# A change to a kernel

A Trainium2 kernel in Tile. Each change is traced through the code before it is run; then its result is given, and at the end why.

## The inputs

The reference program's inputs, by name, type and shape:

~~~text
x: float32 [4, 64, 256, 256]
L0_conv_c1_w: float32 [64, 64, 3, 3]
L0_conv_c1_b: float32 [64]
L0_conv_c2_w: float32 [128, 64]
L0_conv_c2_b: float32 [128]
L0_conv_sh_w: float32 [64, 1, 1, 3]
L0_conv_sh_b: float32 [64]
L0_conv_sv_w: float32 [64, 1, 3, 1]
L0_conv_sv_b: float32 [64]
L0_conv_gate_w: float32 [3, 64]
L0_conv_e0_w1: float32 [2, 64]
L0_conv_e0_b1: float32 [2]
L0_conv_e0_w2: float32 [2, 64]
L0_conv_e0_b2: float32 [2]
L0_conv_e0_w3: float32 [64, 2]
L0_conv_e0_b3: float32 [64]
L0_conv_e1_w1: float32 [4, 64]
L0_conv_e1_b1: float32 [4]
L0_conv_e1_w2: float32 [4, 64]
L0_conv_e1_b2: float32 [4]
L0_conv_e1_w3: float32 [64, 4]
L0_conv_e1_b3: float32 [64]
L0_conv_e2_w1: float32 [8, 64]
L0_conv_e2_b1: float32 [8]
L0_conv_e2_w2: float32 [8, 64]
L0_conv_e2_b2: float32 [8]
L0_conv_e2_w3: float32 [64, 8]
L0_conv_e2_b3: float32 [64]
L0_conv_proj_w: float32 [64, 64]
L0_conv_proj_b: float32 [64]
L1_conv_w1: float32 [64, 64, 3, 3]
L1_conv_b1: float32 [64]
L1_conv_gamma1: float32 [64]
L1_conv_beta1: float32 [64]
L1_conv_w2: float32 [64, 64, 3, 3]
L1_conv_b2: float32 [64]
L1_conv_gamma2: float32 [64]
L1_conv_beta2: float32 [64]
~~~

## The kernel

This version passes the check below.

~~~python
from collections import defaultdict
from contextlib import ExitStack
from itertools import zip_longest
import concourse.bass as bass
import concourse.tile as tile
from concourse import bass_isa, mybir
from concourse._compat import with_exitstack
F32 = mybir.dt.float32
F32R = mybir.dt.float32r
AF = mybir.ActivationFunctionType
ALU = mybir.AluOpType
AX = mybir.AxisListType
PSUM = bass.MemoryType.PSUM
DRAM = bass.MemoryType.DRAM
B, C, H, W = 4, 64, 256, 256
P = 128
NPAIR = H // 2
NSKEW = NPAIR + 1
PW = W + 2
GP = 2
GF = GP * W
NG = NPAIR // GP
NOCT = NG // 2
CG = 4
CPAIR = CG * GP
NCH = NG // CG
LOWS = (2, 4, 8)
NLOW = sum(LOWS)
GN_EPS = 1e-5
BN_EPS = 1e-5
KEEP = 14
QMAX = 127.0
ROUND = 12582912.0
@with_exitstack
def conv_preact_kernel(ctx: ExitStack, tc: tile.TileContext, io, col128, colset, col64):
    nc = tc.nc
    x_s = io["x"].rearrange("b c (two r) w -> b (c two) (r w)", two=2)
    out_v = io["out"].rearrange("b c (r two) w -> b two c r w", two=2)
    const = ctx.enter_context(tc.tile_pool(name="const", bufs=1))
    stat = ctx.enter_context(tc.tile_pool(name="stat", bufs=2))
    ring = ctx.enter_context(tc.tile_pool(name="ring", bufs=3))
    psum = ctx.enter_context(tc.tile_pool(name="psum", bufs=1, space=PSUM))
    dram = ctx.enter_context(tc.tile_pool(name="dram", bufs=1, space=DRAM))
    BANKS = {"c": 2, "a": 2, "p": 1, "k": 1, "o": 2}
    def bank(tag, name):
        return psum.tile([P, GP, W], F32, tag=tag, name=name, bufs=BANKS[tag])
    t1_d = [dram.tile([P, NPAIR, W], F32, name=f"t1_d{b}") for b in range(B)]
    y_d = [dram.tile([P, NPAIR, W], F32, name=f"y_d{b}") for b in range(B)]
    y_v = [t.rearrange("(slot c) (q half) w -> half slot c q w", slot=2, half=2) for t in y_d]
    h1_d = [dram.tile([P, NSKEW, W], F32, name=f"h1_d{b}") for b in range(B)]
    h2_d = [dram.tile([P, NPAIR, W], F32, name=f"h2_d{b}") for b in range(B)]
    def flat(t):
        return t.rearrange("p a b -> p (a b)")
    def chunk_in(name):
        return ring.tile([P, CPAIR + 2, PW], F32, tag="in", name=name)
    def dense_in(name, n):
        return flat(chunk_in(name))[:, 0 : n * W].rearrange("p (a b) -> p a b", b=W)
    layers = ExitStack()
    def split_tiles(pool, name):
        tiles = [
            [pool.tile([P, CPAIR + 1, PW], F32R, name=f"half_{name}{i}{j}", bufs=1) for j in range(2)]
            for i in range(2)
        ]
        for t in (*tiles[0], *tiles[1]):
            nc.gpsimd.memset(t.bitcast(F32)[:, :, 0 : PW : PW - 1], 0.0)
        return tiles
    halves = split_tiles(layers.enter_context(tc.tile_pool(name="halves1", bufs=1)), "1")
    work = layers.enter_context(tc.tile_pool(name="work", bufs=2))
    def chunk_out(name, tag, bufs):
        return work.tile([P, CPAIR, W], F32, tag=tag, name=name, bufs=bufs)
    low = work.tile([P, NG // 4, GF], F32, name="low", bufs=1)
    plan = defaultdict(list)
    def at(step, order, call, *args):
        plan[step, order].append((call, args))
    eps = const.tile([P, 1], F32, name="eps")
    nc.vector.memset(eps, GN_EPS)
    eps_bn = const.tile([P, 1], F32, name="eps_bn")
    nc.vector.memset(eps_bn, BN_EPS)
    ones = const.tile([P, P], F32, name="ones")
    nc.vector.memset(ones, 1.0)
    zeros = const.tile([P, PW], F32, name="zeros")
    nc.vector.memset(zeros, 0.0)
    m128 = const.tile([P, io["m128"].shape[1]], F32, name="m128")
    def c128(name):
        return m128[:, col128[name][0] : col128[name][1]]
    def conv_weights(w):
        return w.rearrange("p (k m o) -> p k m o", k=3, m=2)
    def column(name, n=1):
        return const.tile([P, n], F32, name=name)
    av = const.tile([P, 3, C], F32, name="av")
    sv_sum, sh_sum, sh_bias, tap_bias = (column(n) for n in ("sv_sum", "sh_sum", "sh_bias", "tap_bias"))
    end, ends = column("end", 2), column("ends", 2)
    outer = const.tile([P, W], F32, name="outer")
    wk = const.tile([P, 2, 2, 32], F32, name="wk")
    both = const.tile([P, P], F32, name="both")
    k_bias = column("k_bias")
    pw3 = const.tile([P, C], F32, name="pw3")
    pb3 = column("pb3", 3)
    wq = {n: const.tile([P, 6 * P], F32R, name=f"{n}_q") for n in ("w1", "w2")}
    w_scale = {n: column(f"scale_{n}") for n in ("w1", "w2")}
    sh = c128("sh")
    def weights():
        mset_t = chunk_out("mset", "o", 3)
        mset = flat(mset_t)[:, 0 : io["mset"].shape[1]]
        nc.sync.dma_start(mset, io["mset"])
        m64_t = chunk_out("m64", "o", 3)
        m64 = flat(m64_t)[0:C, 0 : io["m64"].shape[1]]
        nc.sync.dma_start(m64, io["m64"])
        def cset(name):
            return mset[:, colset[name][0] : colset[name][1]]
        def c64(name):
            return m64[:, col64[name][0] : col64[name][1]]
        nc.vector.tensor_tensor(flat(av), cset("c2_a"), cset("sv"), ALU.mult)
        nc.vector.tensor_reduce(sv_sum, c128("sv"), AX.X, ALU.add)
        nc.vector.tensor_reduce(sh_sum, sh, AX.X, ALU.add)
        nc.vector.tensor_scalar(sh_bias, sh_sum, c128("c2_ba"), c128("sh_b"), ALU.mult, ALU.add)
        nc.vector.tensor_scalar(tap_bias, sv_sum, sh_bias, c128("sv_b"), ALU.mult, ALU.add)
        for i in range(2):
            nc.vector.tensor_scalar(end[:, i : i + 1], sh[:, 2 * i : 2 * i + 1], c128("c2_ba"), None, ALU.mult)
        nc.vector.tensor_scalar(ends, end, sv_sum, None, ALU.mult)
        nc.vector.tensor_scalar(outer, zeros[:, 0:W], sh_bias, None, ALU.add)
        nc.vector.tensor_tensor(outer[:, 0 : W : W - 1], outer[:, 0 : W : W - 1], end, ALU.subtract)
        nc.vector.tensor_scalar(outer, outer, c128("sv_outer"), None, ALU.mult)
        nc.vector.memset(wk, 0.0)
        ps = bank("k", "ps_wk")
        nc.tensor.matmul(ps[:, 0, 0:NLOW], c64("c2_k"), c64("w2_t")[:, 0:NLOW], start=True, stop=True)
        for s in range(2):
            half = slice(s * C, s * C + C)
            for i in range(2):
                nc.vector.tensor_copy(wk[half, s, i, 16 * i : 16 * i + NLOW], ps[half, 0, 0:NLOW])
        nc.vector.memset(both, 0.0)
        ps = bank("p", "ps_kb")
        nc.tensor.matmul(ps[:, 0, 0:1], c64("w2_t"), c64("c2_bk"), start=True, stop=True)
        nc.vector.tensor_tensor(k_bias, ps[:, 0, 0:1], c128("e_b2"), ALU.add)
        ps = bank("o", "ps_pw3")
        nc.tensor.matmul(ps[:, 0, 0:C], c64("w3"), c64("proj_t")[:, 0:C], start=True, stop=True)
        nc.vector.tensor_copy(pw3, ps[:, 0, 0:C])
        ps = bank("o", "ps_pb3")
        nc.tensor.matmul(ps[:, 0, 0:3], c64("proj_t"), c64("b3"), start=True, stop=True)
        nc.vector.tensor_copy(pb3, ps[:, 0, 0:3])
        for name in ("w1", "w2"):
            w = cset(name)
            top = stat.tile([P, 1], F32, tag="s1", name=f"top_{name}")
            nc.vector.tensor_reduce(top, w, AX.X, ALU.max, apply_absolute_value=True)
            top_all = stat.tile([P, 1], F32, tag="s2", name=f"top_all_{name}")
            nc.gpsimd.partition_all_reduce(top_all, top, P, bass_isa.ReduceOp.max)
            scale = w_scale[name]
            nc.vector.tensor_scalar(scale, top_all, 1.0 / QMAX, None, ALU.mult)
            inv = stat.tile([P, 1], F32, tag="s3", name=f"inv_{name}")
            nc.vector.reciprocal(inv, scale)
            nc.vector.tensor_scalar(w, w, inv, ROUND, ALU.mult, ALU.add)
            nc.vector.tensor_scalar(w, w, ROUND, None, ALU.subtract)
            nc.vector.tensor_scalar(wq[name], w, QMAX, -QMAX, ALU.min, ALU.max)
    def combine(mv, n, avg, eps_t, out, name):
        mean = out[:, 0:1]
        ps = bank("k", f"ps_m_{name}")
        nc.tensor.matmul(ps[:, 0, 0:n], avg, mv[:, :, 0], start=True, stop=True)
        nc.vector.tensor_reduce(mean, ps[:, 0, 0:n], AX.X, ALU.add)
        nc.vector.tensor_scalar(mean, mean, 1.0 / n, None, ALU.mult)
        d = stat.tile([P, n], F32, tag="cd", name=f"d_{name}")
        nc.vector.tensor_scalar(d, mv[:, :, 0], mean, None, ALU.subtract)
        nc.vector.tensor_tensor(d, d, d, ALU.mult)
        nc.vector.tensor_tensor(d, d, mv[:, :, 1], ALU.add)
        ps = bank("p", f"ps_v_{name}")
        nc.tensor.matmul(ps[:, 0, 0:n], avg, d, start=True, stop=True)
        var = stat.tile([P, 1], F32, tag="cv", name=f"var_{name}")
        nc.vector.tensor_reduce(var, ps[:, 0, 0:n], AX.X, ALU.add)
        nc.scalar.activation(var, var, AF.Sqrt, bias=eps_t, scale=1.0 / n)
        nc.vector.reciprocal(out[:, 1:2], var)
    def group_norm(st, avg, out, name):
        mv = stat.tile([P, 1, 2], F32, tag="mv", name=f"mv_{name}")
        nc.vector.bn_aggr(mv[:, 0, :], flat(st))
        combine(mv, 1, avg, eps, out, name)
    def convolve(ps, w, tiles, i, n, matrices=(0, 1)):
        w = conv_weights(w)
        terms = [(kx, m, t) for m in matrices for kx in range(3) for t in tiles]
        for j, (kx, m, t) in enumerate(terms):
            nc.tensor.matmul(
                ps[:, 0:n, :],
                w[:, kx, m, :],
                t[:, i + m : i + m + n, kx : kx + W],
                start=(j == 0),
                stop=(j == len(terms) - 1),
            )
    def prepare(halves, y, k, a=0, e=CPAIR + 1):
        upper, lower = (t[:, a:e, 1 : 1 + W] for t in halves[k % 2])
        nc.scalar.activation(upper, y[:, a:e, :], AF.Copy)
        nc.vector.tensor_tensor(lower, y[:, a:e, :], upper.bitcast(F32), ALU.subtract)
    gn1, gn2, c1s, c1_bias = {}, {}, {}, {}
    bn1 = const.tile([P, B, 2], F32, name="bn1")
    bn2 = const.tile([P, B, 2], F32, name="bn2")
    st_x, x_in = {}, {}
    def stats_load(b, k, tag, bufs):
        x_in[b, k] = chunk_out(f"xs_in_{b}_{k}", tag, bufs)
        nc.sync.dma_start(flat(x_in[b, k]), x_s[b][:, k * CPAIR * W : (k + 1) * CPAIR * W])
    def stats_group(b, g):
        if g == 0:
            st_x[b] = stat.tile([P, NG, 6], F32, tag="st_x", name=f"st_x{b}")
        t = x_in[b, g // CG]
        i = g % CG * GP
        nc.vector.bn_stats(st_x[b][:, g, :], t[:, i : i + GP, :])
    def stats_end(b):
        own = stat.tile([P, 2], F32, tag="gx", name=f"gx_{b}")
        group_norm(st_x.pop(b), c128("avgx"), own, f"x{b}")
        gn1[b] = stat.tile([P, 2], F32, tag="gn1", name=f"gn1_{b}")
        ps = bank("k", f"ps_gx_{b}")
        nc.tensor.matmul(ps[:, 0, 0:2], c128("from_x"), own, start=True, stop=True)
        nc.vector.tensor_copy(gn1[b], ps[:, 0, 0:2])
        c1s[b] = stat.tile([P, 3, 3, C], F32, tag="c1s", name=f"c1s_{b}")
        nc.vector.tensor_scalar(
            c1s[b].rearrange("p a b c -> p (a b c)"), c128("c1"), gn1[b][:, 1:2], None, ALU.mult
        )
        for half in (slice(0, C), slice(C, P)):
            nc.vector.tensor_reduce(both[half, half], c1s[b][half].rearrange("p a b c -> p c (a b)"), AX.X, ALU.add)
        ps = bank("p", f"ps_cb_{b}")
        nc.tensor.matmul(ps[:, 0, 0:1], both, gn1[b][:, 0:1], start=True, stop=True)
        c1_bias[b] = stat.tile([P, 1], F32, tag="c1b", name=f"c1b_{b}")
        nc.vector.tensor_tensor(c1_bias[b], c128("c1_b"), ps[:, 0, 0:1], ALU.subtract)
    xs_of, hs, xss, k_sb, pooled, open_c, open_a = {}, {}, {}, {}, {}, {}, {}
    queued = mybir.DependencyInfo(mybir.DependencyClass.NoSync, mybir.DependencyReason.DATA)
    finished = mybir.DependencyInfo(mybir.DependencyClass.Sync, mybir.DependencyReason.DATA)
    tick = column("tick")
    phase, between, done = [], [], []
    def depend(ins, others, how):
        for i in others:
            tc.add_manual_dep(ins.ins, i.ins.name, how, reason="bank change")
    def divide(ins):
        if phase:
            last = phase.pop()
            depend(last, phase, queued)
            phase.clear()
            depend(ins, [last], queued)
            done[:] = [nc.gpsimd.memset(tick, 0.0)]
            depend(done[0], [last], finished)
        between[:] = [ins]
    def quarter(ps, out_half, in_half, w, rhs, at_out, **flags):
        o, i = (slice(h * C, h * C + C) for h in (out_half, in_half))
        ins = nc.tensor.matmul(ps[o, at_out[0] : at_out[1], :], w[i], rhs[i], **flags)
        if phase:
            depend(ins, phase[:1], queued)
        else:
            depend(ins, between, queued)
            depend(ins, done, finished)
        phase.append(ins)
    def rounds(*lists):
        for calls in zip_longest(*lists):
            for call in calls:
                if call:
                    quarter(*call[0], **call[1])
    def front_load(b, k):
        x = xs_of[b, k] = chunk_in(f"x_{b}_{k}")
        for half, slot, first in ((0, 1, 0), (0, 2, 1), (1, 0, -1), (1, 1, 2)):
            row, last = 2 * k * CPAIR + first, min(2 * (k + 1) * CPAIR, H - 1)
            if row < 0:
                row, slot = row + 4, slot + 2
            n = (last - row) // 4 + 1
            if slot == 0 or (half, slot) == (0, 1) or n > CG:
                n = min(n, CG + 1)
            else:
                n = min(n, CG)
            nc.sync.dma_start(
                x[half * C : half * C + C, slot : slot + 2 * n - 1 : 2, 1 : 1 + W],
                io["x"][b][:, row : row + 4 * n - 3 : 4, :],
            )
    def front_pad(b, k):
        x, mean = xs_of[b, k], gn1[b][:, 0:1]
        edges = zeros[:, 0 : 2 * CPAIR + 4].rearrange("p (a b) -> p a b", b=2)
        nc.gpsimd.tensor_scalar(x[:, :, 0 : PW : PW - 1], edges, mean, None, ALU.add)
        if k == 0:
            nc.gpsimd.tensor_scalar(x[C:P, 0, :], zeros[C:P], mean[C:P], None, ALU.add)
        if k == NCH - 1:
            nc.gpsimd.tensor_scalar(x[0:C, CPAIR + 1, :], zeros[0:C], mean[0:C], None, ALU.add)
    def conv_tile(b, n, t, in_half, first, last):
        ps, x = open_c[n, t], xs_of[b, n // 2]
        base = 4 * (n % 2) + 1
        if in_half == t:
            terms = ([(1, base), (2, base + 1)], [(0, base), (1, base + 1)])
        elif t == 0:
            terms = ([(0, base - 1)], [(2, base)])
        else:
            terms = ([(0, base + 1)], [(2, base + 2)])
        lists = []
        for out_half in range(2):
            calls = [(ky, kx, slot) for ky, slot in terms[out_half] for kx in range(3)]
            lists.append(
                [
                    (
                        (ps, out_half, in_half, c1s[b][:, ky, kx, :], x[:, slot : slot + 3 : 2, kx : kx + W], (0, GP)),
                        dict(start=(first and i == 0), stop=(last and i == len(calls) - 1)),
                    )
                    for i, (ky, kx, slot) in enumerate(calls)
                ]
            )
        return lists
    def front_conv_a(b, n):
        if n == 0:
            pooled[b] = stat.tile([P, NG], F32, tag="pooled", name=f"pooled_{b}")
        for t in range(2):
            open_c[n, t] = bank("c", f"ps_c_{b}_{n}_{t}")
        rounds(*conv_tile(b, n, 0, 0, True, False), *conv_tile(b, n, 1, 1, True, False))
    def front_conv_b(b, n):
        rounds(*conv_tile(b, n, 1, 0, False, True), *conv_tile(b, n, 0, 1, False, True))
        for t in range(2):
            h = hs[b, n, t] = work.tile([P, GP, W], F32, tag=f"h{t}", name=f"h_{b}_{n}_{t}", bufs=5)
            nc.scalar.activation(flat(h), flat(open_c.pop((n, t))), AF.Gelu, bias=c1_bias[b])
    def taps_lists(b, n, slot, in_half, first, last):
        ps = open_a[n, slot]
        own = [(hs[b, n, t], (0, GP), 0) for t in range(2)]
        above = [(hs[b, n - 1, 1], (0, 1), 1)] if n > 0 else []
        above += [(hs[b, n, 1], (1, 2), 0)]
        below = [(hs[b, n, 0], (0, 1), 1)]
        below += [(hs[b, n + 1, 0], (1, 2), 0)] if n < NOCT - 1 else []
        terms = {
            (0, 0): ([(1, [own[0]])], [(1, [own[1]])]),
            (0, 1): ([(2, [own[0]]), (0, above)], [(0, [own[0]]), (2, [own[1]])]),
            (1, 0): ([(0, [own[0]]), (2, [own[1]])], [(0, [own[1]]), (2, below)]),
            (1, 1): ([(1, [own[0]])], [(1, [own[1]])]),
        }[slot, in_half]
        lists = []
        for out_half in range(2):
            calls = [(tap, *piece) for tap, pieces in terms[out_half] for piece in pieces]
            lists.append(
                [
                    (
                        (ps, out_half, in_half, av[:, tap, :], h[:, q : q + to[1] - to[0], :], to),
                        dict(start=(first and i == 0), stop=(last and i == len(calls) - 1)),
                    )
                    for i, (tap, h, to, q) in enumerate(calls)
                ]
            )
        return lists
    def front_taps_a(b, n):
        for slot in range(2):
            open_a[n, slot] = bank("a", f"ps_a_{b}_{n}_{slot}")
        rounds(*taps_lists(b, n, 1, 0, True, False), *taps_lists(b, n, 0, 1, True, False))
    def front_taps_b(b, n):
        rounds(*taps_lists(b, n, 0, 0, False, True), *taps_lists(b, n, 1, 1, False, True))
        for slot in range(2):
            ps = open_a.pop((n, slot))
            t = work.tile([P, GP, W], F32, tag="t", name=f"t_{b}_{n}_{slot}")
            nc.scalar.activation(flat(t), flat(ps), AF.Identity, bias=tap_bias, scale=sh[:, 1:2])
            nc.vector.scalar_tensor_tensor(
                t[:, :, 1:W], ps[:, :, 0 : W - 1], sh[:, 0:1], t[:, :, 1:W], ALU.mult, ALU.add
            )
            nc.vector.scalar_tensor_tensor(
                t[:, :, 0 : W - 1], ps[:, :, 1:W], sh[:, 2:3], t[:, :, 0 : W - 1], ALU.mult, ALU.add
            )
            nc.vector.tensor_tensor(
                t[:, :, 0 : W : W - 1],
                t[:, :, 0 : W : W - 1],
                ends.unsqueeze(1).to_broadcast([P, GP, 2]),
                ALU.subtract,
            )
            if n == 0 and slot == 0:
                nc.vector.tensor_tensor(t[0:C, 0, :], t[0:C, 0, :], outer[0:C], ALU.subtract)
            if n == NOCT - 1 and slot == 1:
                nc.vector.tensor_tensor(t[C:P, 1, :], t[C:P, 1, :], outer[C:P], ALU.subtract)
            g = 2 * n + slot
            xss[b, g] = work.tile([P, GF], F32, tag="xs", name=f"xs_{b}_{g}", bufs=6)
            nc.scalar.activation(xss[b, g], flat(t), AF.Gelu, accum_out=pooled[b][:, g : g + 1])
    def front_k(b, j):
        ps = bank("k", f"ps_k_{b}_{j}")
        for t in range(2):
            for q in range(4):
                nc.tensor.matmul(
                    flat(ps)[32 * q : 32 * q + 32],
                    wk[:, q % 2, t, :],
                    flat(hs[b, 2 * j + q // 2, t]),
                    start=(t == 0),
                    stop=(t == 1),
                )
        k_sb[b, j] = work.tile([P, GF], F32, tag="k", name=f"k_{b}_{j}")
        nc.scalar.activation(k_sb[b, j], flat(ps), AF.Identity, bias=k_bias)
    def front_proj(b, n, slot):
        g = 2 * n + slot
        ps = bank("p", f"ps_p_{b}_{g}")
        divide(nc.tensor.matmul(flat(ps), c128("proj"), xss[b, g], start=True, stop=True))
        k, i = n // 2, 4 * (n % 2) + 1 + slot
        t1 = xs_of[b, k][:, i : i + 3 : 2, 1 : 1 + W]
        nc.vector.tensor_tensor(t1, ps, t1, ALU.add)
        if g % CG == CG - 1:
            nc.sync.dma_start(t1_d[b][:, k * CPAIR : (k + 1) * CPAIR, :], xs_of[b, k][:, 1 : CPAIR + 1, 1 : 1 + W])
    def front_divide(b, n):
        ps = bank("p", f"ps_n_{b}_{n}")
        divide(nc.tensor.matmul(ps[:, 0, 0:1], ones, ones[:, 0:1], start=True, stop=True))
    def front_q(b, j):
        ps = bank("k", f"ps_q_{b}_{j}")
        for q in range(4):
            nc.tensor.matmul(
                flat(ps)[32 * q : 32 * q + 32], c128("e_w1"), xss.pop((b, 4 * j + q)), start=True, stop=True
            )
        nc.vector.scalar_tensor_tensor(low[:, j, :], flat(ps), c128("e_b1"), k_sb.pop((b, j)), ALU.add, ALU.mult)
    wm, out_bias, ys, st_y = {}, {}, {}, {}
    def gate(b):
        psum_t = stat.tile([P, 1], F32, tag="s1", name=f"psum_{b}")
        nc.vector.tensor_reduce(psum_t, pooled.pop(b), AX.X, ALU.add)
        spread = stat.tile([P, P], F32, tag="spread", name=f"spread_{b}", bufs=1)
        nc.vector.tensor_scalar(spread, ones, psum_t, 1.0 / (H * W), ALU.mult, ALU.mult)
        ps = bank("o", f"ps_g_{b}")
        nc.tensor.matmul(ps[:, 0, 0:3], spread, c128("gate"), start=True, stop=True)
        lg = stat.tile([P, 3], F32, tag="lg", name=f"lg_{b}")
        nc.vector.tensor_copy(lg, ps[:, 0, 0:3])
        mx = stat.tile([P, 1], F32, tag="s2", name=f"mx_{b}")
        nc.vector.tensor_reduce(mx, lg, AX.X, ALU.max)
        nc.vector.tensor_scalar(lg, lg, mx, None, ALU.subtract)
        g = stat.tile([P, 3], F32, tag="gate", name=f"gate_{b}")
        nc.scalar.activation(g, lg, AF.Exp)
        tot = stat.tile([P, 1], F32, tag="s3", name=f"tot_{b}")
        nc.vector.tensor_reduce(tot, g, AX.X, ALU.add)
        nc.vector.reciprocal(tot, tot)
        nc.vector.tensor_scalar(g, g, tot, None, ALU.mult)
        keep = stat.tile([P, 3], F32, tag="keep", name=f"keep_{b}")
        beat = stat.tile([P, 2], F32, tag="beat", name=f"beat_{b}")
        for e in range(3):
            for n, o in enumerate(j for j in range(3) if j != e):
                nc.vector.tensor_tensor(
                    beat[:, n : n + 1], g[:, o : o + 1], g[:, e : e + 1], ALU.is_ge if o < e else ALU.is_gt
                )
            nc.vector.tensor_tensor(keep[:, e : e + 1], beat[:, 0:1], beat[:, 1:2], ALU.mult)
        nc.vector.tensor_scalar(keep, keep, -1.0, 1.0, ALU.mult, ALU.add)
        nc.vector.tensor_tensor(g, g, keep, ALU.mult)
        wm[b] = stat.tile([P, 2, C], F32, tag="wm", name=f"wm_{b}")
        for par in range(2):
            pick = stat.tile([P, 3], F32, tag="pick", name=f"pick_{b}_{par}")
            nc.vector.tensor_tensor(pick, g, c128(f"of_{par}"), ALU.mult)
            row = stat.tile([P, 1], F32, tag="row", name=f"row_{b}_{par}")
            nc.vector.tensor_reduce(row, pick, AX.X, ALU.add)
            nc.vector.tensor_scalar(wm[b][:, par, :], pw3, row, None, ALU.mult)
        pick = stat.tile([P, 3], F32, tag="pick", name=f"pick_{b}_b")
        nc.vector.tensor_tensor(pick, g, pb3, ALU.mult)
        out_bias[b] = stat.tile([P, 1], F32, tag="ob", name=f"ob_{b}")
        nc.vector.tensor_reduce(out_bias[b], pick, AX.X, ALU.add)
        nc.vector.tensor_tensor(out_bias[b], out_bias[b], c128("proj_b"), ALU.add)
    def out_load(b, k):
        ys[b, k] = chunk_out(f"y_{b}_{k}", "o", 3)
        nc.sync.dma_start(ys[b, k], t1_d[b][:, k * CPAIR : (k + 1) * CPAIR, :])
    def out_groups(b, j):
        if j == 0:
            st_y[b] = stat.tile([P, NG, 6], F32, tag="st_y", name=f"st_y{b}", bufs=1)
        pss = []
        for g in (2 * j, 2 * j + 1):
            q = slice(32 * (g % 4), 32 * (g % 4) + 32)
            ps = bank("o", f"ps_o_{b}_{g}")
            nc.tensor.matmul(flat(ps), flat(wm[b])[q], low[q, g // 4, :], start=True, stop=True)
            pss.append(ps)
        for g, ps in zip((2 * j, 2 * j + 1), pss):
            k, i = g // CG, g % CG // 2 * 4 + g % 2
            y = ys[b, k][:, i : i + 3 : 2, :]
            nc.vector.scalar_tensor_tensor(y, ps, out_bias[b], y, ALU.add, ALU.add)
            nc.vector.bn_stats(st_y[b][:, g, :], y)
            if g % CG == CG - 1:
                y = ys.pop((b, k))
                for half in range(2):
                    for slot in range(2):
                        nc.sync.dma_start(
                            y_v[b][half, slot][:, k * CG : (k + 1) * CG],
                            y[half * C : half * C + C, slot : CPAIR - 1 + slot : 2],
                        )
    def out_end(b):
        gn2[b] = const.tile([P, 3], F32, name=f"gn2_{b}")
        group_norm(st_y.pop(b), c128("avg4"), gn2[b][:, 0:2], f"y{b}")
        nc.vector.tensor_scalar(gn2[b][:, 2:3], gn2[b][:, 0:1], gn2[b][:, 1:2], -1.0, ALU.mult, ALU.mult)
    y_in, h_out, st_h = {}, {}, {}
    def conv1_load(b, k):
        y = y_in[b, k] = dense_in(f"yn_{b}_{k}", CPAIR + 1)
        a = 1 if k == 0 else 0
        nc.sync.dma_start(y[:, a : CPAIR + 1, :], y_d[b][:, k * CPAIR + a - 1 : (k + 1) * CPAIR, :])
    def conv1_prepare(b, k):
        y = y_in.pop((b, k))
        a = 1 if k == 0 else 0
        if k == 0:
            nc.gpsimd.memset(y[:, 0, :], 0.0)
        nc.scalar.activation(y[:, a:, :], y[:, a:, :], AF.Identity, bias=gn2[b][:, 2:3], scale=gn2[b][:, 1:2])
        prepare(halves, y, k)
    def conv1(b, s):
        if s == 0:
            st_h[b] = stat.tile([P, NG + 1, 6], F32, tag="st_h", name=f"st_h{b}")
        k, i = s // CG, s % CG * GP
        st = st_h[b]
        ps = bank("ca"[s % 2], f"ps_h_{b}_{s}")
        if s < NG:
            if i == 0:
                h_out[b] = chunk_out(f"h1_{b}_{k}", "s", 2)
            h = h_out[b][:, i : i + GP, :]
            convolve(ps, wq["w1"], halves[k % 2], i, GP)
            nc.scalar.activation(h, ps, AF.Identity, bias=c128("b1"), scale=w_scale["w1"])
            if s == 0:
                nc.vector.bn_stats(st[0:C, NG, :], h[0:C, 0, :])
                nc.vector.bn_stats(st[:, 0, :], h[:, 1, :])
            else:
                nc.vector.bn_stats(st[:, s, :], h)
            if s % CG == CG - 1:
                nc.scalar.dma_start(h1_d[b][:, k * CPAIR : (k + 1) * CPAIR, :], h_out.pop(b))
        else:
            h = stat.tile([P, 1, W], F32, tag="h_end", name=f"h_end_{b}")
            convolve(ps, wq["w1"], halves[(NCH - 1) % 2], CPAIR, 1, (0,))
            nc.scalar.activation(h, ps[:, 0:1, :], AF.Identity, bias=c128("b1"), scale=w_scale["w1"])
            nc.vector.bn_stats(st[C:P, NG, :], h[C:P, 0, :])
            nc.scalar.dma_start(h1_d[b][:, NPAIR:NSKEW, :], h)
            nc.vector.bn_aggr(bn1[:, b, :], flat(st_h.pop(b)))
    for k in range(NCH):
        stats_load(0, k, *(("s", 2), ("o", 3))[k % 2])
        if k == 0:
            nc.sync.dma_start(m128, io["m128"])
        for g in range(k * CG, (k + 1) * CG):
            stats_group(0, g)
    for k in range(2):
        front_load(0, k)
    weights()
    stats_end(0)
    for k in range(2):
        front_pad(0, k)
    F_STEPS = NOCT
    CONV1 = B * F_STEPS
    def plan_front(b):
        t = b * F_STEPS
        for k in range(NCH):
            if b > 0 or k >= 2:
                at(t + 2 * k - 1, 0, front_load, b, k)
                at(t + 2 * k - 1, 1, front_pad, b, k)
        for n in range(NOCT):
            at(t + n, 2, front_conv_a, b, n)
            at(t + n, 5, front_conv_b, b, n)
            at(t + n + 2, 6, front_taps_a, b, n)
            at(t + n + 2, 9, front_taps_b, b, n)
            at(t + n + 3, 3, front_proj, b, n, 0)
            at(t + n + 3, 7, front_proj, b, n, 1)
        for j in range(NG // 4):
            at(t + 2 * j + 3, 4, front_k, b, j)
            at(t + 2 * j + 4, 8, front_q, b, j)
        if b == 0:
            for n in range(3):
                at(n, 3, front_divide, b, n)
                at(n, 7, front_divide, b, n)
        at(t + NOCT + 2, 1, gate, b)
    def plan_stats(b, t, per):
        for k in range(NCH):
            at(t + int((k - 1) * CG / per), 0, stats_load, b, k, "s", 2)
        for g in range(NG):
            at(t + int(g / per), 10, stats_group, b, g)
        at(t + int(NG / per) + 1, 10, stats_end, b)
    def plan_out(b, t, per, order):
        for k in range(NCH):
            at(t + int((k - 1.5) * 2 / per) - 1, 0, out_load, b, k)
        for j in range(NG // 2):
            at(t + int(j / per), order, out_groups, b, j)
        at(t + int(NG / 2 / per) + 1, 10, out_end, b)
    def plan_conv1(b):
        t = CONV1 + b * (NG + 1)
        for k in range(NCH):
            at(CONV1 - 1 + 2 * k if b == 0 and k < 3 else t + 4 * k - 9, 0, conv1_load, b, k)
            at(t + (-1, 2)[k] if b == 0 and k < 2 else t + 4 * k - 4, 1, conv1_prepare, b, k)
        for s in range(NG + 1):
            at(t + s, 2, conv1, b, s)
    for b in range(B):
        plan_front(b)
        if b < B - 1:
            plan_stats(b + 1, b * F_STEPS + 2, 2.35)
        plan_out(b, (b + 1) * F_STEPS + 3, 1.25 if b < B - 1 else 0.25, 4)
        plan_conv1(b)
    for key in sorted(plan):
        for call, args in plan[key]:
            call(*args)
    def bn_affine(mv, gamma, beta, out, name):
        ms = stat.tile([P, 2], F32, tag="ms", name=f"ms_{name}")
        combine(mv, B, c128("avg2"), eps_bn, ms, name)
        nc.vector.tensor_tensor(out[:, 0:1], ms[:, 1:2], c128(gamma), ALU.mult)
        t = stat.tile([P, 1], F32, tag="s1", name=f"t_{name}")
        nc.vector.tensor_tensor(t, ms[:, 0:1], out[:, 0:1], ALU.mult)
        nc.vector.tensor_tensor(out[:, 1:2], c128(beta), t, ALU.subtract)
    h_in = {}
    chunks = [(b, k) for b in range(B) for k in range(NCH)]
    def conv2_load(i):
        b, k = chunks[i]
        h = h_in[i] = dense_in(f"h_{b}_{k}", CPAIR + 1)
        nc.sync.dma_start(h, h1_d[b][:, k * CPAIR : (k + 1) * CPAIR + 1, :])
    def conv2_prepare(i):
        b, k = chunks[i]
        h = h_in.pop(i)
        cuts = (0, GP + 1, CPAIR + 1) if i == 0 else (0, CPAIR + 1)
        for a, e in zip(cuts, cuts[1:]):
            nc.scalar.activation(h[:, a:e, :], h[:, a:e, :], AF.Relu, bias=ss1[:, 1:2], scale=ss1[:, 0:1])
            if k == 0 and a == 0:
                nc.gpsimd.memset(h[C:P, 0, :], 0.0)
            if k == NCH - 1:
                nc.gpsimd.memset(h[0:C, CPAIR, :], 0.0)
            prepare(halves2, h, k, a, e)
    for i in range(2):
        conv2_load(i)
    ss1 = const.tile([P, 2], F32, name="ss1")
    bn_affine(bn1, "g1", "be1", ss1, "bn1")
    layers.close()
    kept = ctx.enter_context(tc.tile_pool(name="kept", bufs=1, reuse_waits="tile"))
    halves_pool = ExitStack()
    halves2 = split_tiles(
        halves_pool.enter_context(tc.tile_pool(name="halves2", bufs=1, reuse_waits="tile")), "2"
    )
    conv2_prepare(0)
    h2 = {}
    def chunk_h2(b, k):
        h2[b, k] = kept.tile([P, CPAIR, W], F32, tag="h2", name=f"h2_{b}_{k}", bufs=KEEP)
        return h2[b, k]
    for i, (b, k) in enumerate(chunks):
        if k == 0:
            st = stat.tile([P, NG, 6], F32, tag="st_h", name=f"st_h2_{b}")
        h = chunk_h2(b, k)
        for n in range(CG):
            if n == 0 and i + 2 < len(chunks):
                conv2_load(i + 2)
            if n == 0 and i + 1 < len(chunks):
                conv2_prepare(i + 1)
            ps = bank("ca"[n % 2], f"ps_h2_{b}_{k}_{n}")
            convolve(ps, wq["w2"], halves2[k % 2], n * GP, GP)
            o = h[:, n * GP : (n + 1) * GP, :]
            nc.scalar.activation(o, ps, AF.Identity, bias=c128("b2"), scale=w_scale["w2"])
            nc.vector.bn_stats(st[:, k * CG + n, :], o)
        if i < len(chunks) - KEEP:
            nc.scalar.dma_start(h2_d[b][:, k * CPAIR : (k + 1) * CPAIR, :], h)
            del h2[b, k]
        if k == NCH - 1:
            nc.vector.bn_aggr(bn2[:, b, :], flat(st))
    steps = chunks[-KEEP:] + chunks[:-KEEP]
    shift = const.tile([P, B], F32, name="shift")
    ss2 = const.tile([P, 2], F32, name="ss2")
    y_of = {}
    halves_pool.close()
    end = ctx.enter_context(tc.tile_pool(name="end", bufs=2, reuse_waits="tile"))
    AHEAD = 4
    def end_load(i):
        b, k = steps[i]
        if i % 5 < 3:
            y_of[i] = dense_in(f"y_end_{b}_{k}", CPAIR)
        else:
            y_of[i] = end.tile([P, CPAIR, W], F32, tag="y", name=f"y_end_{b}_{k}")
        nc.sync.dma_start(y_of[i], y_d[b][:, k * CPAIR : (k + 1) * CPAIR, :])
    for i in range(AHEAD):
        end_load(i)
    bn_affine(bn2, "g2", "be2", ss2, "bn2")
    for b in range(B):
        nc.vector.tensor_scalar(shift[:, b : b + 1], gn2[b][:, 2:3], ss2[:, 1:2], None, ALU.add)
    for i, (b, k) in enumerate(steps):
        if i + AHEAD < len(steps):
            end_load(i + AHEAD)
        y, h = y_of.pop(i), h2.pop((b, k))
        v = end.tile([P, CPAIR, W], F32, tag="v", name=f"v_{b}_{k}")
        nc.scalar.activation(v, y, AF.Identity, bias=shift[:, b : b + 1], scale=gn2[b][:, 1:2])
        nc.vector.scalar_tensor_tensor(h, h, ss2[:, 0:1], v, ALU.mult, ALU.add)
        nc.vector.scalar_tensor_tensor(h, h, 0.0, y, ALU.max, ALU.add)
        for par in range(2):
            nc.sync.dma_start(out_v[b, par][:, k * CPAIR : (k + 1) * CPAIR, :], h[par * C : (par + 1) * C])
        j = i - 3 + KEEP
        if i >= 3 and j < len(steps):
            b2, k2 = steps[j]
            nc.sync.dma_start(chunk_h2(b2, k2), h2_d[b2][:, k2 * CPAIR : (k2 + 1) * CPAIR, :])
def _packed(parts, rows):
    import numpy as np
    at, cols, n = {}, [], 0
    for name, a in parts.items():
        a = np.asarray(a).reshape(rows, -1)
        at[name] = (n, n + a.shape[1])
        cols.append(a)
        n += a.shape[1]
    return np.ascontiguousarray(np.concatenate(cols, axis=1)), at
def _layout(a):
    import numpy as np
    f = np.float32
    def pair(t, taps):
        z = np.zeros_like(t[..., 0, :])
        return np.concatenate(
            [np.stack([z if k is None else t[..., k, :] for k in outs], -2) for outs in taps]
        )
    N = None
    TO_SKEWED = (((N, 0), (0, 1)), ((1, 2), (2, N)))
    TO_ALIGNED = (((1, 0), (0, N)), ((N, 2), (2, 1)))
    def conv(w, how):
        t = w.transpose(1, 3, 2, 0)
        return np.stack([pair(t, taps) for taps in how], 2)
    def twice(v):
        return np.concatenate([v, v])
    def diagonal(m):
        z = np.zeros_like(m)
        return np.concatenate([np.concatenate([m, z], 1), np.concatenate([z, m], 1)])
    def rank_rows(v):
        v = np.concatenate([v, np.zeros((16 - NLOW, v.shape[1]), f)])
        return np.tile(v, (8, 1))
    e = [{k: np.asarray(a[f"L0_conv_e{i}_{k}"]) for k in ("w1", "b1", "w2", "b2", "w3", "b3")} for i in range(3)]
    l0 = {k[8:]: np.asarray(v) for k, v in a.items() if k.startswith("L0_conv_")}
    l1 = {k[8:]: np.asarray(v) for k, v in a.items() if k.startswith("L1_conv_")}
    w1, w2 = (np.concatenate([x[k] for x in e]) for k in ("w1", "w2"))
    w3 = np.concatenate([x["w3"] for x in e], axis=1)
    low_b1, low_b2 = (np.concatenate([x[k] for x in e])[:, None] for k in ("b1", "b2"))
    sv = l0["sv_w"].reshape(C, 3)
    c2_a = l0["c2_w"][:C].T
    expert = np.repeat(np.arange(3), LOWS)
    of = np.zeros((2, 4, 2, 16, 3), f)
    for par in range(2):
        of[par, :, par, np.arange(NLOW), expert] = 1.0
    chan = np.arange(P) % C
    m128 = {
        "c1": twice(l0["c1_w"].transpose(1, 2, 3, 0)),
        "e_w1": diagonal(np.concatenate([w1.T, np.zeros((C, 16 - NLOW), f)], 1)),
        "proj": diagonal(l0["proj_w"].T),
        "avg4": (chan[:, None] // 2 == chan[None] // 2).astype(f) / 4,
        "avg2": (chan[:, None] == chan[None]).astype(f) / 2,
        "avgx": (np.arange(P)[:, None] // 4 == np.arange(P)[None] // 4).astype(f) / 4,
        "from_x": (np.arange(P)[:, None] == 2 * chan[None]).astype(f),
        "gate": twice(l0["gate_w"].T),
        "of_0": of[0], "of_1": of[1],
        "sh": twice(l0["sh_w"].reshape(C, 3)),
        "sv": twice(sv), "sv_outer": np.concatenate([sv[:, 0], sv[:, 2]]),
        "e_b1": rank_rows(low_b1), "e_b2": rank_rows(low_b2),
        "c1_b": twice(l0["c1_b"]), "c2_ba": twice(l0["c2_b"][:C]), "sh_b": twice(l0["sh_b"]),
        "sv_b": twice(l0["sv_b"]), "proj_b": twice(l0["proj_b"]),
        "b1": twice(l1["b1"]), "g1": twice(l1["gamma1"]), "be1": twice(l1["beta1"]),
        "b2": twice(l1["b2"]), "g2": twice(l1["gamma2"]), "be2": twice(l1["beta2"]),
    }
    mset = {
        "w1": conv(l1["w1"], TO_SKEWED), "w2": conv(l1["w2"], TO_ALIGNED),
        "c2_a": twice(np.stack([c2_a] * 3, 1)), "sv": twice(np.stack([sv.T] * C)),
    }
    m64 = {
        "c2_k": np.tile(l0["c2_w"][C:], (1, 2)),
        "c2_bk": l0["c2_b"][C:],
        "w2_t": rank_rows(w2).T,
        "w3": rank_rows(w3.T).T,
        "proj_t": np.tile(l0["proj_w"].T, (1, 2)),
        "b3": np.stack([x["b3"] for x in e], 1),
    }
    return _packed(m128, P), _packed(mset, P), _packed(m64, C)
def kernel(**inputs):
    import numpy as _np
    import concourse.bacc as _bacc
    from concourse.bass_utils import run_bass_kernel_spmd as _run
    (m128, col128), (mset, colset), (m64, col64) = _layout(inputs)
    arrays = {"x": _np.ascontiguousarray(inputs["x"]), "m128": m128, "mset": mset, "m64": m64}
    nc = _bacc.Bacc("TRN2", target_bir_lowering=False, num_devices=1, dynamic_dma_scratch_size=1024)
    io = {n: nc.dram_tensor(f"in_{n}", a.shape, F32, kind="ExternalInput").ap() for n, a in arrays.items()}
    io["out"] = nc.dram_tensor("out_0", (B, C, H, W), F32, kind="ExternalOutput").ap()
    with tile.TileContext(nc) as tc:
        conv_preact_kernel(tc, io, col128, colset, col64)
    r = _run(nc, [{f"in_{n}": a for n, a in arrays.items()}], core_ids=[0])
    return r.results[0]["out_0"]
~~~

## The check

Each version is built for the chip and then run in the instruction-level simulator with its race detector on. The run must end, and the outputs must be finite and agree with the reference within bounds. A version can fail by a data race, a semaphore race, a deadlock, NaN or inf, wrong values, a read of memory that it has not written, or a refusal by the build. The simulator fills memory that was never written with NaN and refuses most reads of bytes that still belong to an earlier tile. Tile gives a tile its slot at its first write; tiles of one tag take their slots in the order in which the code first writes them, while other ready work may be reordered; a deadlock over slots is found when the kernel is built. The race detector takes semaphore waits and drains, with what follows from them, as order. Queue order serves between TensorE's matmuls and transposes, except in the row-tile case below; on another engine it does not order a compute instruction's write after an earlier compute instruction's read, whatever the distance. It also counts as data races, when nothing orders them, two engines on one PSUM bank and 32-partition quadrant, reads included; two matmuls from different row tiles of one tiling mode into one bank and quadrant; and two Pool instructions in which different Q7 cores both read or both write the same 16 partitions, the cores being counted from each operand's start partition. A wait on an engine's compute instruction covers its earlier compute instructions. Most reads of SBUF or PSUM bytes last written under another tensor's name are refused, padding included.

## Change 1, to the kernel above

~~~diff
--- before.py
+++ after.py
@@ -182,10 +182,12 @@
                 start=(j == 0),
                 stop=(j == len(terms) - 1),
             )
-    def prepare(halves, y, k, a=0, e=CPAIR + 1):
+    def prepare(halves, y, k, a=0, e=CPAIR + 1, do=("upper", "lower")):
         upper, lower = (t[:, a:e, 1 : 1 + W] for t in halves[k % 2])
-        nc.scalar.activation(upper, y[:, a:e, :], AF.Copy)
-        nc.vector.tensor_tensor(lower, y[:, a:e, :], upper.bitcast(F32), ALU.subtract)
+        if "upper" in do:
+            nc.scalar.activation(upper, y[:, a:e, :], AF.Copy)
+        if "lower" in do:
+            nc.vector.tensor_tensor(lower, y[:, a:e, :], upper.bitcast(F32), ALU.subtract)
     gn1, gn2, c1s, c1_bias = {}, {}, {}, {}
     bn1 = const.tile([P, B, 2], F32, name="bn1")
     bn2 = const.tile([P, B, 2], F32, name="bn2")
@@ -466,12 +468,14 @@
         a = 1 if k == 0 else 0
         nc.sync.dma_start(y[:, a : CPAIR + 1, :], y_d[b][:, k * CPAIR + a - 1 : (k + 1) * CPAIR, :])
     def conv1_prepare(b, k):
-        y = y_in.pop((b, k))
+        y = y_in[b, k]
         a = 1 if k == 0 else 0
         if k == 0:
             nc.gpsimd.memset(y[:, 0, :], 0.0)
         nc.scalar.activation(y[:, a:, :], y[:, a:, :], AF.Identity, bias=gn2[b][:, 2:3], scale=gn2[b][:, 1:2])
-        prepare(halves, y, k)
+        prepare(halves, y, k, do=("upper",))
+    def conv1_lower(b, k):
+        prepare(halves, y_in.pop((b, k)), k, do=("lower",))
     def conv1(b, s):
         if s == 0:
             st_h[b] = stat.tile([P, NG + 1, 6], F32, tag="st_h", name=f"st_h{b}")
@@ -517,7 +521,7 @@
         for k in range(NCH):
             if b > 0 or k >= 2:
                 at(t + 2 * k - 1, 0, front_load, b, k)
-                at(t + 2 * k - 1, 1, front_pad, b, k)
+                at(t + 2 * k - 1, 6, front_pad, b, k)
         for n in range(NOCT):
             at(t + n, 2, front_conv_a, b, n)
             at(t + n, 5, front_conv_b, b, n)
@@ -535,13 +539,13 @@
         at(t + NOCT + 2, 1, gate, b)
     def plan_stats(b, t, per):
         for k in range(NCH):
-            at(t + int((k - 1) * CG / per), 0, stats_load, b, k, "s", 2)
+            at(t + int((k - 1) * CG / per), 11, stats_load, b, k, "s", 2)
         for g in range(NG):
             at(t + int(g / per), 10, stats_group, b, g)
         at(t + int(NG / per) + 1, 10, stats_end, b)
     def plan_out(b, t, per, order):
         for k in range(NCH):
-            at(t + int((k - 1.5) * 2 / per) - 1, 0, out_load, b, k)
+            at(t + int((k - 1.5) * 2 / per) - 1, 5, out_load, b, k)
         for j in range(NG // 2):
             at(t + int(j / per), order, out_groups, b, j)
         at(t + int(NG / 2 / per) + 1, 10, out_end, b)
@@ -550,6 +554,7 @@
         for k in range(NCH):
             at(CONV1 - 1 + 2 * k if b == 0 and k < 3 else t + 4 * k - 9, 0, conv1_load, b, k)
             at(t + (-1, 2)[k] if b == 0 and k < 2 else t + 4 * k - 4, 1, conv1_prepare, b, k)
+            at(t + (-1, 2)[k] if b == 0 and k < 2 else t + 4 * k - 4, 10, conv1_lower, b, k)
         for s in range(NG + 1):
             at(t + s, 2, conv1, b, s)
     for b in range(B):
@@ -558,9 +563,12 @@
             plan_stats(b + 1, b * F_STEPS + 2, 2.35)
         plan_out(b, (b + 1) * F_STEPS + 3, 1.25 if b < B - 1 else 0.25, 4)
         plan_conv1(b)
-    for key in sorted(plan):
-        for call, args in plan[key]:
-            call(*args)
+    with tc.manual_schedule(
+        engines={mybir.EngineType.SP, mybir.EngineType.DVE, mybir.EngineType.Pool}
+    ):
+        for key in sorted(plan):
+            for call, args in plan[key]:
+                call(*args)
     def bn_affine(mv, gamma, beta, out, name):
         ms = stat.tile([P, 2], F32, tag="ms", name=f"ms_{name}")
         combine(mv, B, c128("avg2"), eps_bn, ms, name)
~~~

### Trace

**Step 1. The diff, hunk by hunk.**
- `prepare` gains `do`: the ACT copy into `upper` and the DVE subtract into `lower` can be issued apart. Buffer: `halves[k % 2]`.
- `conv1_prepare` keeps `y_in[b, k]` and writes only `upper`. New `conv1_lower` pops it and writes `lower`. Ring tag "in", 3 slots.
- `front_pad` moves from order 1 to order 6 (Pool, ring tag "in").
- `stats_load` moves from order 0 to 11 (SP, tag "s", 2 slots).
- `out_load` moves from order 0 to 5 (SP, tag "o", 3 slots).
- `conv1_lower` is planned at order 10 in the step of its `conv1_prepare`.
- The plan loop runs inside `tc.manual_schedule(engines={SP, DVE, Pool})`. The body of that call is not printed. Its name and arguments say that these three queues keep the written order; ACT and PE are not named.

Constants: NPAIR=128, NG=64, NOCT=F_STEPS=32, NCH=16, CG=4, CONV1=128.

**Step 2. Split of `prepare`.** Is `lower` written before `conv1` reads it? For b=0, k=0: prepare is at (127, 1), lower at (127, 10), and `conv1` s=0 at (128, 2). For k=1: 130, 130, and first read at 132. In general the lower half is at t+4k-4, order 10, with the first read at t+4k, order 2. The write over chunk k-2 comes after that chunk's last convolution at t+4k-5. For the next image, k=1 writes `halves[1]` at t+65, after the s=64 read at t+64. Every read finds its bytes written.

**Step 3. `front_pad` at order 6.** Chunk k is padded at (t+2k-1, 6) and first convolved at (t+2k, 2). Step t+2k-1 convolves n=2k-1, which reads chunk k-1. `gn1[b+1]` comes from `stats_end` at 32b+2+27+1 = 32b+30, one step before the pad at 32b+31. The `tick` memsets on Pool follow matmuls already written. The pads are in time.

**Step 4. Ring "in" under strict SP order.** Can a load wait for a slot whose release stands later on SP? x(b,k) ends with the `t1_d` store at (t+2k+4, 7); x(b,k+3) loads at t+2k+5. At the change of use, x(3,13), x(3,14) and x(3,15) end at 126, 128 and 130, while yn(0,0), yn(0,1) and yn(0,2) load at 127, 129 and 131. yn(0,3) loads at 131, and yn(0,0) was last read at (127, 10). Later, the load at 4k-9 follows chunk k-3's lower at 4k-16. This ring always frees earlier in the text.

**Step 5. Tag "s", 2 slots.** Stats load k+2 is at t+int((4k+4)/2.35), order 11. Chunk k's last group is 4k+3, at t+int((4k+3)/2.35), order 10. The load's step is never smaller, and order 11 follows 10. The first read of chunk k is at int(4k/2.35), at least one step after its load at int((4k-4)/2.35). The order 11 closes it.

**Step 6. Tag "o" within one image, per=1.25.** Chunk k ends with `out_groups` j=2k+1 at t+int((2k+1)/1.25), order 4, including the stores `nc.sync.dma_start(y_v[b]...)`. The load of k+3 is at t+int((2k+3)/1.25)-1. With x=(2k+1)/1.25 that is int(x+0.6), never below int(x), and order 5 comes after 4. First trip: load 3 is at t+1, chunk 0 ends at t+0. Inside one image no load precedes its release.

**Step 7. Tag "o" across images.** Image 0 to 1: load(1,0) is at 67-3=64, and image 0 has t=35, so chunk 13 ended at 35+21=56. Image 1 to 2 is the same, shifted by 32. Image 3 has per=0.25 and t=131: load(3,0) is at 131+int(-1.5·2/0.25)-1 = 131-12-1 = 118, order 5. Image 2 has t=99:
- load(2,12): 99+int(16.8)-1 = 114
- load(2,13): 99+int(18.4)-1 = 116
- load(2,14): 99+int(20.0)-1 = 118, order 5, entered in the plan before image 3
- load(2,15): 99+int(21.6)-1 = 119
- chunk 11 ends with j=23: 99+int(18.4) = 117
- chunk 12 uses j=24 at 99+int(19.2) = 118 and j=25 at 99+int(20.0) = 119, order 4
- chunk 13 ends with j=27 at 99+int(21.6) = 120

So at (118, 5), load(2,14) takes the slot of chunk 11. The three slots then hold chunks 12, 13 and 14 of image 2. load(3,0) is next in the same list and is the fourth tile. Its first write is the SP DMA itself.

**Step 8. Who releases chunk 12?** Its last accessors are under `if g % CG == CG - 1`, g=51, j=25: four `nc.sync.dma_start` stores that read `y`. They are at (119, 4), after load(3,0) in the written SP order. The Trainium skill's DMA page says that a semaphore wait of a DMA sits on the issuing sequencer before dispatch, so a held load holds the SP instructions behind it. load(3,0) needs chunk 12's slot, chunk 12 needs its stores, and the stores stand behind load(3,0). Chunks 13 and 14 do not help: their stores are on SP too and come later still. DVE can finish the arithmetic of j=25 but cannot issue the stores. The cycle does not depend on timing.

Was this cycle present before? The load was written at (118, 0), even earlier, but the scheduler could put the ready stores of chunk 12 before it on SP. Tag order then only bound load(2,15) behind load(3,0), and chunk 12's release needed neither. The fixed SP order takes that freedom away.

**Step 9. Remaining image 3 loads.** load(3,1) is at 126 and load(3,2) at 134. Later, load k+3 at 8k+11 follows chunk k's end at 8k+4. Only step 118 is crossed. The DRAM source is no concern: `t1_d[3]` chunk 0 is stored at step 100.

**Step 10. Weighing.** The split, pads, ring "in" and tag "s" hold. The certain fault is the "o" slot at step 118, where an in-order SP queue puts a load before the stores that free its slot. A slot deadlock is found when the kernel is built, before any value is computed. The remaining doubt is the unprinted body of `manual_schedule`. The forecast is a deadlock.

Verdict before the run: it deadlocks (chance of passing: 7 in 100).

### Result

The version deadlocked.

~~~text
DeadlockException: Deadlock detected!
Tile y_3_0_12675 (needed by I-12676, InstDMACopy from kernel.py::438) is waiting for a slot of tag 'o' of pool 'work' (bufs=3); all of that tag's slots are held by y_2_12_12237, y_2_13_12451, y_2_14_12657.
Tile ps_o_2_56_12971 (needed by I-12972, InstMatmult from kernel.py::446) is waiting for a slot of tag 'o' of pool 'psum' (bufs=2); all of that tag's slots are held by ps_o_2_54_12867, ps_o_2_55_12869.
Tile ps_k_3_11_12979 (needed by I-12980, InstMatmult from kernel.py::367) is waiting for a slot of tag 'k' of pool 'psum' (bufs=1); all of that tag's slots are held by ps_q_3_10_12912.
If the tiles on a line above must be live at the same time, raise bufs= for their tag or give some of them another tag.
  line 747, in kernel: with tile.TileContext(nc) as tc:
~~~

## Trying a fix

Steps 7 and 8 found this: `y_3_0` waits for a slot of tag 'o' held by `y_2_12`, `y_2_13` and `y_2_14`. With load(2,15) at (119, 5) taking chunk 12's slot, load(3,0) must follow chunk 13's stores at (120, 4).

~~~diff
--- before.py
+++ after.py
@@ -546,5 +546,5 @@
     def plan_out(b, t, per, order):
         for k in range(NCH):
-            at(t + int((k - 1.5) * 2 / per) - 1, 5, out_load, b, k)
+            at(t + max(int((k - 1.5) * 2 / per) - 1, -11), 5, out_load, b, k)
         for j in range(NG // 2):
             at(t + int(j / per), order, out_groups, b, j)
~~~

The bound moves only load(3,0), from step 118 to (120, 5), after chunk 13's stores and before its first use at 131. Load(3,1) at 126 follows chunk 14's end at 122; load(3,2) at 134 follows chunk 15's at 123. No buffer is added. The two PSUM waits likely follow from the stalled SP loads. Fixed Pool order, with pads now directly before `tick` memsets, could still expose a race. A pass is more likely than not. Chance of passing: 77 in 100.

The patched version passed the check.

The pass bears out the cause; the patched version was not run on a chip. The patch cures the fault. It gives up two steps of the lead of `load(3,0)`, 118 to 120, and keeps the fixed queues and later orders. The bound -11 was counted for these `per` values. The race feared between pads and `tick` memsets was not reported. The hunks were not tested alone, so none is proven by itself.

## Why change 1 failed

A load's first write takes the slot, so on a queue kept in written order the stores that release that slot must be written before it. `per=0.25` breaks this: it stretches image 3's lead, `int((k - 1.5) * 2 / per) - 1`, to -13 steps, back into image 2's last chunks. The passing kernel wrote the load equally early, but its SP order was free, so ready stores could go first.

On a chip. The build stops while the instructions are being ordered, so no program exists and nothing reaches a chip.

The trace in hindsight. The forecast was right, and steps 7 and 8 decided it.

Two details are false. Step 7: "load(3,0) is next in the same list"; `front_conv_b(3, 22)` lies between, since `plan_front(3)` runs before `plan_out(3)`. It issues nothing on SP. Step 9: "Only step 118 is crossed"; with `load(3,0)` ahead of it, `load(2,15)` at (119, 5) needs the slot of chunk 13, whose stores come at (120, 4). That is a second crossing, which the patched version lacks because `load(3,0)` comes after `load(2,15)`, at (120, 5).

Steps 1, 8 and 10 rested on the unprinted body of `manual_schedule`; both results fit the assumed fixed order.

To carry over. When a change fixes the written order of a DMA queue, list for each pool tag the step and order of every load and of the stores or other last uses that release the slot it takes, above all where one image's early loads overlap the previous image's last chunks at a different `per`.
